# A change to a kernel

A Trainium2 kernel in raw Bass. Each change is traced through the code before it is run; then its result is given, and at the end why.

## The inputs

From the reference program:

~~~python
kernel_name = 'mk_gnn_preln_d1_gnn_r8_e1dc40'
_drawn_inputs = setup_inputs
def setup_inputs(seed: int=0):
    np.random.seed(seed)
    _w = jnp.asarray
    def _rec_inputs():
        import jax
        import jax.numpy as jnp
        _gk = jax.random.key(seed)
        x = -0.000202 + 1 * jax.random.normal(jax.random.fold_in(_gk, 1), (12500, 128), jnp.float32)
        src = jax.random.randint(jax.random.fold_in(_gk, 2), (200000,), 0, 12500, jnp.int32)
        dst = jax.random.randint(jax.random.fold_in(_gk, 3), (200000,), 0, 12500, jnp.int32)
        _o = jnp.argsort(dst, stable=True)
        src = src[_o]
        dst = dst[_o]
        edge_attr_128 = -8.16379e-05 + 0.999858 * jax.random.normal(jax.random.fold_in(_gk, 12), (200000, 128), jnp.float32)
        edge_weight = jax.random.uniform(jax.random.fold_in(_gk, 13), (200000,), jnp.float32, 0.0, 0.999998)
        return (x, src, dst, edge_attr_128, edge_weight)
    x, src, dst, edge_attr_128, edge_weight = _rec_inputs()
    def _L0_gnn_setup():
        import jax, jax.numpy as jnp
        import numpy as np
        N_NODES = 6250
        N_EDGES = 100000
        D = 128
        EPS = 1e-12
        key = jax.random.key(seed)
        ks = jax.random.split(key, 12)
        s = 1.0 / np.sqrt(D)
        return {'node_features': jax.random.normal(ks[0], (N_NODES, D), jnp.float32), 'edge_features': jax.random.normal(ks[1], (N_EDGES, D), jnp.float32), 'src': jax.random.randint(ks[2], (N_EDGES,), 0, N_NODES, jnp.int32), 'dst': jax.random.randint(ks[3], (N_EDGES,), 0, N_NODES, jnp.int32), 'edge_weight_raw': jax.random.uniform(ks[4], (N_EDGES,), jnp.float32), 'W_pool': jax.random.normal(ks[5], (D, D), jnp.float32) * s, 'b_pool': jnp.zeros((D,), jnp.float32), 'W1_self': jax.random.normal(ks[6], (D, D), jnp.float32) * s, 'W1_neigh': jax.random.normal(ks[7], (D, D), jnp.float32) * s, 'b1': jnp.zeros((D,), jnp.float32), 'W2_self': jax.random.normal(ks[8], (D, D), jnp.float32) * s, 'W2_neigh': jax.random.normal(ks[9], (D, D), jnp.float32) * s, 'b2': jnp.zeros((D,), jnp.float32)}
    _L0_gnn_all = _L0_gnn_setup()
    _L0_gnn_in = {k: v for k, v in _L0_gnn_all.items() if k in ('W_pool', 'b_pool', 'W1_self', 'W1_neigh', 'b1', 'W2_self', 'W2_neigh', 'b2')}
    del _L0_gnn_all
    return {'x': x, 'src': src, 'dst': dst, 'edge_attr_128': edge_attr_128, 'edge_weight': edge_weight, 'L0_gnn_W_pool': _L0_gnn_in['W_pool'], 'L0_gnn_b_pool': _L0_gnn_in['b_pool'], 'L0_gnn_W1_self': _L0_gnn_in['W1_self'], 'L0_gnn_W1_neigh': _L0_gnn_in['W1_neigh'], 'L0_gnn_b1': _L0_gnn_in['b1'], 'L0_gnn_W2_self': _L0_gnn_in['W2_self'], 'L0_gnn_W2_neigh': _L0_gnn_in['W2_neigh'], 'L0_gnn_b2': _L0_gnn_in['b2']}
def setup_inputs(seed=0):
    import zlib
    import numpy as np
    out = dict(_drawn_inputs(seed))
    spreads = {'L0_gnn_b_pool': (0.0, 0.8), 'L0_gnn_b1': (0.0, 0.8), 'L0_gnn_b2': (0.0, 0.1)}
    factors = {'edge_weight': 8.0, 'L0_gnn_W_pool': 8.0, 'L0_gnn_W1_neigh': 8.0, 'L0_gnn_W2_neigh': 8.0}
    for name, (base, spread) in spreads.items():
        noise = np.random.default_rng([zlib.crc32(name.encode()), seed]).standard_normal(out[name].shape)
        drawn = base * np.exp(spread * noise) if base else spread * noise
        out[name] = jnp.asarray(drawn.astype(out[name].dtype))
    for name, factor in factors.items():
        out[name] = (out[name] * factor).astype(out[name].dtype)
    return out
~~~

## The kernel

This version passes the check below. Parts that the changes do not touch are left out, as marked.

~~~python
from contextlib import ExitStack
import concourse.bass as bass
from concourse import mybir
P = 128
D = 128
N = 12500
E = 200000
NT = 98
NP = NT * P
TS = 1563
EP = TS * P
T = 16
NB = (TS + T - 1) // T
GT = 4
NGR = (NT + GT - 1) // GT
NG = 16
NX = 16
NS = 3
RW = D + 1
NRS = 3
K = 88
LOADS = [1, 1, 2, 4, 5, 6, 6]
NGX = NGR + K // GT
# ... lines 24 to 33 stand in the diff
NHOT = 4
def quad_steps(u):
    phase, t, n = QUADS[u]
    t = (t + n + 25) // 4 * 4
    while t % 16 == 8 or phase == 0 and any(t + i in XAT for i in range(4)):
        t += 4
    return range(t, t + 4)
def quad_mul(u):
    return QUADS[u][0] * TS + quad_steps(u)[-1] + 1
PICKS = {(phase, t + j * n // NJ): [] for phase, t, n in QUADS for j in range(NJ)}
for u, (phase, t, n) in enumerate(QUADS):
    for j in range(NJ):
        PICKS[phase, t + j * n // NJ].append((u, j))
SOURCES = {(phase, t // T - 3): u for u, (phase, t, n) in enumerate(QUADS)}
# ... lines 48 to 85 stand in the diff
    return XAT[t] if t in XAT else K + AT[t]
NEG = -1.0e38
TINY = 1e-12
ALU = mybir.AluOpType
ACT = mybir.ActivationFunctionType
F32 = mybir.dt.float32
BF16 = mybir.dt.bfloat16
I32 = mybir.dt.int32
TWO = 0x40000000
U8 = mybir.dt.uint8
def tiles_of(g):
    if g >= NGR:
        return range(NGR * GT + (g - NGR) * GT, NGR * GT + (g - NGR + 1) * GT)
    return range(g * GT, min(g * GT + GT, NT))
# ... lines 100 to 109 stand in the diff
assert max(OWN) + AHEAD < TS and OWN_FIRST > len(SPLIT) + AHEAD
def own_groups(b):
    return [g for g in range(3 * b, 3 * b + 3) if 0 <= g < NGR]
def own_load_block(g):
# ... lines 114 to 120 stand in the diff
    scan2 = nc.dram_tensor("scan2", (EP, D), F32).ap()
    own1tab = nc.dram_tensor("own1_tab", (NP, D), F32).ap()
    owntab = nc.dram_tensor("own_tab", (NP, D), F32).ap()
    codes = nc.dram_tensor("codes", (QN, 8 * P), BF16).ap()
    with ExitStack() as ctx:
        def sb(name, shape, dt=F32):
            return ctx.enter_context(nc.sbuf_tensor(name, shape, dt))
        def ps(name, shape, dt=F32):
            return ctx.enter_context(nc.psum_tensor(name, shape, dt))
        def sem(name):
            return ctx.enter_context(nc.semaphore(name))
# ... lines 132 to 140 stand in the diff
        TMP = S[:, NS - 1, :, :].rearrange("p t d -> p (t d)")[:, 0:TS]
        SRC = sb("SRC", [P, TS], I32)
        nh, nl = T * NT, T * P
        CP = sb("CP", [P, nh + nl])
        CUR = CP[:, 0:TS].bitcast(I32)
        PRV = CP[:, nh:nh + TS].bitcast(I32)
        HI = CP[:, 0:nh].bitcast(BF16).rearrange("p (k n t) -> p k n t", k=4, t=8)
        LO = CP[:, nh:nh + nl].bitcast(BF16).rearrange("p (k n t) -> p k n t", k=4, t=8)
        EW = sb("EW", [P, TS])
        M = sb("M", [P, TS])
        C = sb("C", [P, TS])
        WS = sb("WS", [P, TS])
        HL = sb("HL", [P, TS + 1])
        HB = HL[:, :].bitcast(BF16)[:, 0:TS]
        LB = HL[:, :].bitcast(BF16)[:, TS + 1:2 * TS + 1]
# ... lines 156 to 162 left out
        at = [0]
        def part(*shape):
# ... lines 165 to 167 left out
            at[0] += n
            assert at[0] <= K * D
            v = U[:, at[0] - n:at[0]]
# ... lines 171 to 175 left out
        LU = (K * D - at[0]) // (GT * P // 2) * GT
        LOU = U[:, at[0]:at[0] + LU * P // 2].bitcast(BF16).rearrange("p (n d) -> p n d", d=D)
# ... lines 178 to 192 left out
        qi = sb("qi", [P, 1], I32)
# ... lines 194 to 196 left out
        q = sb("q", [P, 1], I32)
        ac = sb("ac", [P, 1])
        eqf = sb("eqf", [P, 1])
        dg = S[:, NS - 1, :, :].rearrange("p t d -> p (t d)")[:, TS:TS + 2 * P].rearrange("p (k n) -> p k n", k=2)
# ... lines 201 to 205 left out
        iot = scr[:, :].bitcast(I32)
# ... lines 207 to 217 left out
        eidx = sb("eidx", [P, NT], I32)
# ... lines 219 to 225 left out
        ki = rn[:, :].bitcast(I32)
# ... lines 227 to 229 left out
        pR = [ps(f"pR{i}", [P, 512]) for i in range(2)]
# ... lines 231 to 243 left out
        s_st = sem("s_st")
        s_norm = sem("s_norm")
        s_tp = sem("s_tp")
        s_h0 = sem("s_h0")
        s_pm = sem("s_pm")
        s_feat = sem("s_feat")
        s_fst = [sem(f"s_fst{i}") for i in range(3)]
        s_v = sem("s_v")
        s_dg = sem("s_dg")
        s_bc = sem("s_bc")
# ... lines 254 to 263 stand in the diff
        s_ws = sem("s_ws")
        s_hl = sem("s_hl")
        s_m = sem("s_m")
        s_c = sem("s_c")
        s_sst = [sem(f"s_sst{i}") for i in range(NS)]
        s_oh = sem("s_oh")
        s_hist = sem("s_hist")
        s_hc = sem("s_hc")
        s_cum = sem("s_cum")
        s_e = sem("s_e")
# ... lines 274 to 291 left out
        s_hst = [sem(f"s_hst{i}") for i in range(3)]
        s_qt = sem("s_qt")
        s_qh = sem("s_qh")
        s_qp = sem("s_qp")
        s_qc = sem("s_qc")
        s_x2 = [sem(f"s_xx{i}") for i in range(3)]
        s_y = sem("s_y")
        s_si = [sem(f"s_si{i}") for i in range(2)]
        s_o2 = sem("s_o2")
        s_od = sem("s_od")
        s_ac = sem("s_ac")
        s_pq = sem("s_pq")
        s_qi = sem("s_qi")
# ... lines 305 to 311 stand in the diff
        def rows(tab, g):
            n = len(tiles_of(g))
            return tab[g * GT * P:(g * GT + n) * P, :].rearrange("(j p) d -> p j d", p=P)
        def uses(slot, n, of):
            return len(range(slot, of, n))
        def all_done(eng, sems, of, times=1):
            for i, s in enumerate(sems):
                eng.wait_ge(s, 16 * uses(i, len(sems), of) * times)
        def arrived(eng, sems, i, of=0, times=1):
            n = len(sems)
            eng.wait_ge(sems[i % n], 16 * (times * uses(i % n, n, of) + i // n + 1))
        iota2 = pC[:, :].bitcast(BF16).rearrange("p (n t) -> p n t", t=8)
        def bank(g):
            return g % 2 if g < NGR else 0
        def low_tile(phase, j):
            if phase == 0:
                return LO1[:, j, :]
            return LOU[:, j, :] if j < LU else LOH[:, j - LU, :]
        def third(phase, g, k):
            r = tiles_of(g)
            a, c = r[0], r[-1] + 1
            if k < 2:
                return AB[:, a:c, k, :]
# ... lines 335 to 340 stand in the diff
            second = (pR[0], pC)[QUADS[u][0]]
            return (pM[0][:, :, :].rearrange("p a b -> p (a b)"), second[:, :])[u % 2]
        def sources(phase):
            return (pR[1], pH)[phase][:, :]
        def raw(g):
            if g >= NGR:
                return XR[:, (g - NGR) * GT:(g - NGR + 1) * GT, :]
            return A[:, g * GT:g * GT + len(tiles_of(g)), :]
        def in_quad(bank, n):
            return bank[:, 0:n * P].rearrange("p (k n) -> p k n", k=n)
        def turned(g):
            return F[:, g % 3, :, :] if g >= NGR else raw(g)
        def projected(g):
            return raw(g) if g >= NGR else F[:, g % 3, 0:len(tiles_of(g)), :]
        def raw_arrived(eng, g):
            if g >= NGR:
                for i in range((g - NGR) * GT, (g - NGR + 1) * GT):
# ... lines 358 to 371 stand in the diff
            def load_x(g):
                sp.dma_start(X[:, g % 3, 0:len(tiles_of(g)), :], rows(x, g)).then_inc(s_x2[g % 3], 16)
            sp.dma_start(SRC[:, 0:K], src[:, 0:K]).then_inc(s_srcx, 16)
            g = 0
            for i, n in enumerate(LOADS):
                a, c = g * GT, min((g + n) * GT, NT)
                sp.dma_start(A[:, a:c, :], x[a * P:c * P, :].rearrange("(j p) d -> p j d", p=P)).then_inc(s_x[i], 16)
                g += n
                if i == 1:
                    sp.dma_start(W[:, 0, :], w_pool).then_inc(s_w, 16)
                    sp.dma_start(BB[:, :], b_pool.rearrange("(a d) -> a d", a=1).to_broadcast([P, D])).then_inc(s_bb, 16)
                if i == 3:
                    sp.dma_start(SRC[:, K:TS], src[:, K:TS]).then_inc(s_src, 16)
# ... lines 385 to 391 stand in the diff
            for i, w in enumerate((w1s, w1n, w2s, w2n)):
                sp.dma_start(W[:, i + 1, :], w).then_inc(s_b, 16)
            for g in range(NGR):
                sp.wait_ge(s_feat, g + 1)
# ... lines 396 to 418 stand in the diff
                    if (phase, b) in SOURCES:
                        load_sources(SOURCES[phase, b])
                    if phase == 0:
                        for g in own_groups(b - 3):
                            load_feat(g)
                        for g in own_groups(b - 1):
                            store_own1(g)
                    if phase:
                        for g in range(NGR):
                            if b == own_load_block(g):
# ... lines 429 to 438 stand in the diff
                    sp.dma_start(tab[:, r[0]:r[-1] + 1, :], SR[phase][:, b % NS, 0:len(r), 0:w])\
                        .then_inc(s_sst[b % NS], 16)
            def load_nodes(g):
                if g >= 3:
                    sp.wait_ge(s_qt, g - 2)
                sp.dma_start(RST[:, g % 3, 0:len(tiles_of(g)), :], rows(htab, g)).then_inc(s_ring[g % 3], 16)
            def store_own(g):
                sp.wait_ge(s_qc, g + 1)
                sp.dma_start(rows(owntab, g), F[:, g % 3, 0:len(tiles_of(g)), :]).then_inc(s_os[g % 3], 16)
            def load_own(g):
                sp.dma_start(RST[:, g % 3, 0:len(tiles_of(g)), :], rows(owntab, g)).then_inc(s_ring[g % 3], 16)
            def load_sources(u):
                phase = QUADS[u][0]
                if phase == 0:
                    sp.wait_ge(s_mul, max(t for t, i in XAT.items() if i * D < NT * P // 2 + 8 * P) + 1)
                else:
                    sp.wait_ge(s_hist, NB)
# ... lines 456 to 464 left out
            def load_feat(g):
# ... lines 466 to 468 left out
                sp.dma_start(raw(g), rows(feat, g)).then_inc(s_ring[g % 3], 16)
            def load_own1(g):
                if g >= 3:
                    sp.wait_ge(s_rst, g - 2)
                sp.dma_start(X[:, g % 3, 0:len(tiles_of(g)), :], rows(own1tab, g)).then_inc(s_ring[g % 3], 16)
# ... lines 474 to 477 left out
            for g in range(NGR):
                sp.wait_ge(s_hn, g + 1)
                sp.dma_start(rows(htab, g), A[:, g * GT:g * GT + len(tiles_of(g)), :])\
                    .then_inc(s_hst[g % 3], 16)
# ... lines 482 to 484 left out
            all_done(sp, s_os, NGR, 2)
# ... lines 486 to 489 left out
            for g in range(NGR):
                sp.wait_ge(s_y, g + 1)
                sp.dma_start(rows(out, g), F[:, g % 3, 0:len(tiles_of(g)), :]).then_inc(s_ost[g % 3], 16)
# ... lines 493 to 495 left out
            all_done(sp, s_ost, NGR)
        @block.gpsimd
        def _(pool):
# ... lines 499 to 503 left out
            pool.iota(qi[:, :], pattern=[[0, 1]], base=-1, channel_multiplier=TS).then_inc(s_cst, 1)
# ... lines 505 to 509 left out
            def gather(dst, table, idx, s):
                pool.indirect_dma_start(out=dst, out_offset=None, in_=table,
                                        in_offset=bass.IndirectOffsetOnAxis(ap=idx, axis=0)).then_inc(s, 16)
            def edge_phase(phase):
                table = (feat, htab)[phase]
                for t in [t for ph, t in GORD if ph == phase]:
                    n = slot_of(phase, t)
                    if n >= NG:
                        ph, before = GORD[n - NG]
                        pool.wait_ge(s_mul, ph * TS + before + 1)
                    c = column(t)
                    gather(G[:, n % NG, :], table, SRC[:, c:c + 1], s_g[n % NG])
            def fix_runs(phase):
                tab = (scan1, scan2)[phase]
                w = (RW, D)[phase]
                all_done(pool, s_sst, NB, phase + 1)
                if phase == 0:
                    pool.wait_ge(s_q, 1)
                gather(FR[:, 0:w], tab, q[:, 0:1], s_fg)
                pool.wait_ge(s_ff, phase + 1)
                pool.indirect_dma_start(out=tab, out_offset=bass.IndirectOffsetOnAxis(ap=q[:, 0:1], axis=0),
                                        in_=FR[:, 0:w], in_offset=None).then_inc(s_fs, 16)
                pool.wait_ge(s_fs, 16 * (phase + 1))
            def node_rows(phase):
                tab = (scan1, scan2)[phase]
# ... lines 535 to 537 left out
                for j in range(NT):
# ... lines 539 to 543 left out
                    gather(NR[:, g % NRS, j % GT, 0:w], tab, eidx[:, j:j + 1], s_n[j % (NRS * GT)])
            pool.wait_ge(s_srcx, 16)
            for t, i in XAT.items():
# ... lines 547 to 550 left out
            all_done(pool, s_fst, NGR)
# ... lines 552 to 554 left out
            all_done(pool, s_hst, NGR)
# ... lines 556 to 559 left out
        def _(act):
            def deviation(g):
                r = tiles_of(g)
# ... lines 563 to 565 left out
            def normalise(g):
                act.wait_ge(s_st, g + 1)
                for j in tiles_of(g):
# ... lines 569 to 573 left out
                act.activation(projected(g), projected(g), ACT.Relu).then_inc(s_feat, 1)
            act.wait_ge(s_v, 1)
            for i in range(NGR + 3):
                if i < NGR:
                    deviation(i)
                if 0 <= i - 1 < NGR:
                    normalise(i - 1)
                if 0 <= i - 3 < NGR:
                    rectify(i - 3)
# ... lines 583 to 616 stand in the diff
                else:
                    arrived(act, s_g, n)
                    v = G[:, n % NG, :]
                if t % 4 == 0 and (phase or t >= 8):
                    act.wait_ge(s_cmb, phase * TS + max(t - 4, 0))
                act.activation(scaled(t), v, ACT.Copy, scale=EW[:, t:t + 1]).then_inc(s_mul, 1)
                if (phase, t) in TAKEN:
                    u = TAKEN[phase, t]
# ... lines 625 to 638 stand in the diff
                    arrived(act, s_sst, b - NS)
                act.activation(S[:, b % NS, 0:len(r), D], WS[:, r[0]:r[-1] + 1], ACT.Copy).then_inc(s_wc, 1)
                if b == 1:
                    act.activation(HB[:, :], PRV, ACT.Copy)
                    act.activation(LB[:, :], CUR, ACT.Copy).then_inc(s_hl, 1)
                if 0 <= b - 1 < NGX - NGR:
                    deviation(NGR + b - 1)
                if 0 <= b - 2 < NGX - NGR:
                    normalise(NGR + b - 2)
                if 0 <= b - 5 < NGX - NGR:
                    rectify(NGR + b - 5)
            for g in range(NGR):
                r = tiles_of(g)
# ... lines 652 to 656 left out
                act.wait_ge(s_ssq, g + 1)
                act.activation(nr[:, r[0]:r[-1] + 1], ss[:, r[0]:r[-1] + 1], ACT.Sqrt).then_inc(s_nsq, 1)
                act.wait_ge(s_rn, g + 1)
                for j in r:
                    ins = act.activation(A[:, j, :], RST[:, g % 3, j % GT, :], ACT.Relu,
                                         scale=rn[:, j:j + 1])
                ins.then_inc(s_hn, 1)
            act.wait_ge(s_nt, NGR)
            all_done(act, s_hst, NGR)
# ... lines 666 to 671 stand in the diff
                            n = len(tiles_of(g))
                            act.wait_ge(s_qt, g + 1)
                            act.activation(NTT[:, g % 2, 0:n, :], in_quad(pR[0], n), ACT.Copy).then_inc(s_qh, 1)
        @block.vector
        def _(dve):
            chain = [0]
            def link(ins):
                chain[0] += 1
                ins.then_inc(s_v, 1)
# ... lines 681 to 683 left out
            def stats(g):
                raw_arrived(dve, g)
                for j in tiles_of(g):
                    ins = dve.bn_stats(st6[:, g % 2, j % GT, :], raw(g)[:, j % GT, :])
                link(ins)
                for j in tiles_of(g):
                    ins = dve.bn_aggr(mv[:, j, :], st6[:, g % 2, j % GT, :])
                ins.then_inc(s_var, 1)
            def scales(g):
                r = tiles_of(g)
# ... lines 694 to 698 left out
            def turn(g):
                dve.wait_ge(s_tp, g + 1)
                if g == NGR:
                    all_done(dve, s_fst, NGR)
                if g >= NGR + 3:
                    dve.wait_ge(s_pm, g - 2)
                dve.tensor_copy(turned(g), pT[bank(g)][:, 0:len(tiles_of(g)), :]).then_inc(s_h0, 1)
            def add_bias(g):
# ... lines 707 to 709 left out
                n = len(tiles_of(g))
# ... lines 711 to 713 left out
            for i in range(NGR + 3):
                if i < NGR:
                    stats(i)
                if 0 <= i - 1 < NGR:
                    scales(i - 1)
                if 0 <= i - 2 < NGR:
                    turn(i - 2)
                if 0 <= i - 3 < NGR:
                    add_bias(i - 3)
# ... lines 723 to 730 stand in the diff
                    link(dve.tensor_scalar(ints[:, 0:4 * P], ints[:, 4 * P:8 * P], P, None, ALU.add))
                    link(dve.tensor_scalar(ints, ints, 16, TWO, ALU.logical_shift_left, ALU.bitwise_or))
                    dve.tensor_copy(QB[0:QN, :], QX[0:QN, :]).then_inc(s_qe, 1)
            dve.wait_ge(s_ew, 16)
            dve.wait_ge(s_cst, 8)
            dve.wait_ge(s_c, 1)
            dve.wait_ge(s_qs, 16)
            def prelude():
                dve.tensor_copy(TMP[:, :], CUR[:, :])
                link(dve.tensor_copy(qb[:, :], qi[:, :]))
                dve.tensor_tensor(eqf[:, :], TMP[:, 0:1], TMP[:, TS - 1:TS], ALU.is_equal)
# ... lines 742 to 750 left out
                dve.tensor_scalar(kcode[:, :].bitcast(I32), ki[:, :].rearrange("p (j k) -> p j k", k=2)[:, :, 1],
                                  16, TWO, ALU.logical_shift_left, ALU.bitwise_or)
                dve.tensor_scalar(dg[:, 0, :], ident[:, :], ac[:, 0:1], None, ALU.mult)
                dve.tensor_scalar(dg[:, 1, :], ident[:, :], TMP[:, TS - 1:TS], None, ALU.mult).then_inc(s_dg, 1)
# ... lines 755 to 766 left out
            def combine(phase, t):
                b, i = t // T, t % T
                g = scaled(t)
                o = SR[phase][:, b % NS, i, 0:D]
                if i == 0 and b >= NS:
                    arrived(dve, s_sst, b - NS, phase * NB)
                elif i == 0 and phase:
                    dve.wait_ge(s_sst[b], 16 * uses(b, NS, NB))
                if t % 4 == 0:
                    dve.wait_ge(s_mul, phase * TS + min(t + 4, TS))
# ... lines 777 to 779 left out
                dve.wait_ge(s_cmb, phase * TS + t)
                prev = SR[phase][:, (t - 1) // T % NS, (t - 1) % T, 0:D]
# ... lines 782 to 802 left out
            def run_ends():
                dve.wait_ge(s_hist, NB)
# ... lines 805 to 827 left out
                dve.tensor_tensor(FR[:, 0:D], FR[:, 0:D], scr[:, :],
                                  (ALU.add, ALU.max)[phase == 0]).then_inc(s_ff, 1)
            def pick(u, j):
                phase, k = QUADS[u][0], u * NJ + j
                if j == 0:
                    arrived(dve, s_si, u)
                    dve.wait_ge(s_o2, k)
                    link(dve.tensor_copy(sources(phase), SE[phase][:, u % 2, :]))
                if k >= NHOT:
# ... lines 837 to 848 stand in the diff
                dve.tensor_tensor(raw(g), in_quad(pR[g % 2], n), BO[0][:, :].unsqueeze(1).to_broadcast([P, n, D]),
                                  ALU.add).then_inc(s_rc, 1)
            def keep_own(g):
                dve.wait_ge(s_qp, g + 1)
                if g >= 3:
                    arrived(dve, s_os, g - 3, NGR)
                n = len(tiles_of(g))
                dve.tensor_tensor(F[:, g % 3, 0:n, :], in_quad(pR[1], n),
                                  BO[1][:, :].unsqueeze(1).to_broadcast([P, n, D]), ALU.add).then_inc(s_qc, 1)
            def beside(b, i):
                if i == T - 1 and b == 0:
                    prelude()
                if i == 0 and b == H0:
                    dve.wait_ge(s_hl, 1)
                for k in hist_of(b):
                    if i == (3, 11)[k % 2]:
                        one_hots(k)
                if (b, i) == (HE + 1, 12):
                    run_ends()
                if (b, i) == (HE + 2, 6):
                    run_indices()
# ... lines 870 to 877 stand in the diff
                    stats(NGR + b - 1)
                if i == 7 and 0 <= b - 3 < NGX - NGR:
                    turn(NGR + b - 3)
                if i == 14 and 0 <= b - 4 < NGX - NGR:
                    add_bias(NGR + b - 4)
            for b in range(NB):
                for t in steps_of(b):
                    combine(0, t)
                    for u, j in PICKS.get((0, t), ()):
                        pick(u, j)
                    beside(b, t % T)
            carry(0)
            dve.wait_ge(s_od, K1)
            def node_scales(g):
                r = tiles_of(g)
# ... lines 893 to 899 left out
            def copy_rows(phase, g):
                n = len(tiles_of(g))
# ... lines 902 to 905 left out
            def add_scaled(phase, g, to):
                dve.wait_ge(s_mm, phase * NGR + g + 1)
                arrived(dve, s_ring, g, NGR, (1, 3)[phase])
                for j in tiles_of(g):
                    ins = dve.scalar_tensor_tensor(out=to[:, j % GT, :], in0=pM[g % 2][:, j % GT, :],
# ... lines 911 to 913 left out
            for i in range(NGR + 1):
# ... lines 915 to 919 left out
                if i < NGR:
                    node_scales(i)
                    copy_rows(0, i)
                if i >= 1:
                    r = tiles_of(i - 1)
                    c = slice(r[0], r[-1] + 1)
                    dve.wait_ge(s_nsq, i)
                    link(dve.tensor_scalar(nr[:, c], nr[:, c], TINY, None, ALU.max))
                    dve.reciprocal(rn[:, c], nr[:, c]).then_inc(s_rn, 1)
# ... lines 929 to 936 stand in the diff
                    pick(u, j)
            carry(1)
            for i in range(NGR + 1):
                if i >= 1:
                    g = i - 1
                    n = len(tiles_of(g))
                    link(add_scaled(1, g, pM[g % 2]))
                    arrived(dve, s_x2, g)
                    if g >= 3:
# ... lines 946 to 952 left out
        def _(pe):
            def project(o, lhs, w):
                return pe.matmul(o, lhs, W[:, w, :], start=True, stop=True)
            def turn(g):
# ... lines 957 to 959 left out
                for j in tiles_of(g):
                    ins = pe.transpose(pT[bank(g)][:, j % GT, :], raw(g)[:, j % GT, :], ident[:, :])
                ins.then_inc(s_tp, 1)
            def pool_features(g):
# ... lines 964 to 966 left out
                for j in tiles_of(g):
# ... lines 968 to 977 left out
            def histogram(k):
                pe.wait_ge(s_oh, k + 1)
                r = steps_of(k)
                for i, t in enumerate(r):
                    v = 2 * (k % 2) + i // 8
                    ins = pe.matmul(pH[:, 0:NT], LO[:, v, :, i % 8], HI[:, v, :, i % 8],
                                    start=(t == 0), stop=(t == TS - 1))
                ins.then_inc(s_hist, 1)
            def read_picked(u):
                pe.wait_ge(s_ac, u + 1)
                if u >= 1:
                    pe.wait_ge(s_mul, quad_mul(u - 1))
                for i in range(4):
                    ins = pe.transpose(pT[0][:, i, :], ROWS[QUADS[u][0]][:, i * P:(i + 1) * P], ident[:, :])
                ins.then_inc(s_pq, 1)
            def picks(phase, t):
                for u, j in PICKS.get((phase, t), ()):
# ... lines 995 to 1001 stand in the diff
                    for i in range(2):
                        hot = HOT[phase][:, k % NHOT, 4 * P * i:4 * P * (i + 1)]
                        v = 2 * j + i
                        pe.matmul(picked(u), AB[:, v, 0, :], hot, start=(v == 0), stop=False)
                        pe.matmul(picked(u), AB[:, v, 1, :], hot, start=False, stop=False)
                        ins = pe.matmul(picked(u), low_tile(phase, v), hot, start=False, stop=(v == NT - 1))
                    ins.then_inc(s_od, 1)
                if (phase, t) in READ:
                    read_picked(READ[phase, t])
            def project_own1(g):
                if g >= 2:
                    pe.wait_ge(s_rc, g - 1)
                n = len(tiles_of(g))
                for i, j in enumerate(tiles_of(g)):
                    ins = project(in_quad(pR[g % 2], n)[:, i, :], A[:, j, :], 1)
                ins.then_inc(s_rp, 1)
# ... lines 1018 to 1026 stand in the diff
                    if phase == 0:
# ... lines 1028 to 1034 stand in the diff
                    pe.wait_ge(s_dg, 1)
                    pe.matmul(pC[:, 0:P], ones[:, :], dg[:, 0, :], start=True, stop=True)
                    pe.matmul(pC[:, P:2 * P], ones[:, :], dg[:, 1, :], start=True, stop=True).then_inc(s_bc, 1)
                if 0 <= b - 3 < NGX - NGR:
                    turn(NGR + b - 3)
                if 0 <= b - 4 < NGX - NGR:
                    pool_features(NGR + b - 4)
                for g in own_groups(b):
# ... lines 1043 to 1050 stand in the diff
                    if t == T * (HE + 2):
                        pe.wait_ge(s_hc, 1)
                        pe.matmul(pC[:, 256:256 + NT], upper[:, :], deg[:, :], start=True, stop=True)
                        pe.matmul(pC[:, 0:NT], ones[:, :], deg[:, :], start=True,
                                  stop=True).then_inc(s_cum, 1)
            def carry(phase):
                pe.wait_ge(s_cmb, (phase + 1) * TS)
                last = TS - 1
                pe.transpose(pC[:, 0:P], SR[phase][:, last // T % NS, last % T, 0:D], ident[:, :]).then_inc(s_lt, 1)
                pe.wait_ge(s_cx, phase + 1)
                pe.transpose(pC[:, P:2 * P], CX[:, 0:P], ident[:, :]).then_inc(s_cp, 1)
            def node_stage(phase, read):
                for g in range(NGR):
                    k = phase * NGR + g
                    for j in tiles_of(g):
# ... lines 1066 to 1071 left out
                    for j in tiles_of(g):
# ... lines 1073 to 1077 left out
            def turn_own(g):
# ... lines 1079 to 1081 left out
                n = len(tiles_of(g))
                for i in range(n):
                    ins = pe.transpose(in_quad(pR[0], n)[:, i, :], RST[:, g % 3, i, :], ident[:, :])
                ins.then_inc(s_qt, 1)
            def project_own(g):
                pe.wait_ge(s_qh, g + 1)
                if g >= 1:
                    pe.wait_ge(s_qc, g)
                n = len(tiles_of(g))
                for i in range(n):
                    ins = project(in_quad(pR[1], n)[:, i, :], NTT[:, g % 2, i, :], 3)
# ... lines 1093 to 1099 stand in the diff
                    g = OWN[t + AHEAD]
                    if g < NGR:
                        turn_own(g)
                    if g >= 1:
# ... lines 1104 to 1110 stand in the diff
    import concourse.bacc as bacc
    from concourse.bass_utils import run_bass_kernel_spmd
    def filled(a, before, n, value):
        a = np.asarray(a)
        o = np.full((n,) + a.shape[1:], value, a.dtype)
        o[before:before + a.shape[0]] = a
        return o
    dstx = filled(dst, 1, EP + 1, N)
    dstx[0] = -1
# ... lines 1120 to 1127 stand in the diff
    arrays, args = {}, []
    for name, a in zip(_NAMES, given):
        a = np.ascontiguousarray(np.asarray(a))
        arrays[f"in_{name}"] = a
        args.append(nc.dram_tensor(f"in_{name}", a.shape, mybir.dt.from_np(a.dtype), kind="ExternalInput").ap())
    out = nc.dram_tensor("out_0", (NP, D), F32, kind="ExternalOutput").ap()
    build(nc, *args, out)
    r = run_bass_kernel_spmd(nc, [arrays], core_ids=[0])
    return r.results[0]["out_0"][:N]
~~~

## The check

Each version is built for the chip and then run in the instruction-level simulator with its race detector on. The run must end, and the outputs must be finite and agree with the reference within bounds. A version can fail by a data race, a semaphore race, a deadlock, NaN or inf, wrong values, a read of memory that it has not written, or a refusal by the build. The simulator fills memory that was never written with NaN and refuses most reads of bytes that still belong to an earlier tile.

## Change 1, to the kernel above

~~~diff
--- before.py
+++ after.py
@@ -24,10 +24,10 @@
 XAT = {128 + 6 * i: i for i in range(K)}
 SEQ = [t for t in range(TS) if t not in XAT]
 NJ = NT // 2
-SPL = 76
+SPL = 40
 SPL1 = 160
-Q1 = [(0, 568 + 68 * i, 68) for i in range(14)]
-Q2 = [(1, SPL + 62 * i, 62) for i in range(22)]
+Q1 = [(0, 568 + 64 * i, 64) for i in range(15)]
+Q2 = [(1, SPL + 59 * i, 59) for i in range(25)]
 QUADS = Q1 + Q2
 QN = len(QUADS)
 K1 = len(Q1) * NJ
@@ -48,38 +48,16 @@
 TAKEN = {(phase, t + n + 7): u for u, (phase, t, n) in enumerate(QUADS)}
 READ = {(phase, t + n + 11): u for u, (phase, t, n) in enumerate(QUADS)}
 SPLIT = [(g, k) for r in range(0, NGR, 2) for k in range(3) for g in range(r, min(r + 2, NGR))]
-SPLIT_AT = {gk: n for n, gk in enumerate(SPLIT)}
-assert len(SPLIT) < SPL
-SPLIT_STEPS = {SPL1 + 4 * n: n for n in range(len(SPLIT))}
+SPLIT_STEPS = [{n: SPL1 + 4 * n for n in range(len(SPLIT))}, {n: n // 2 for n in range(len(SPLIT))}]
+SPLIT_PLACES = [{t: [n for n in places if places[n] == t] for t in places.values()} for places in SPLIT_STEPS]
+assert max(SPLIT_PLACES[1]) < SPL
 PAT = {(QUADS[u][0], t): (u, i) for u in range(QN) for i, t in enumerate(quad_steps(u))}
-RL = 16
-CH = P // RL
-NGS = 2
-STEPS = (SEQ, range(TS))
-PER = 6.9
-RATE = 1.4
-def chunk_block(phase, c):
-    return STEPS[phase][int(PER * c)] // T
-def row_block(phase, m):
-    return (STEPS[phase][int(P * (m + 1) / RATE)] + 8 + T - 1) // T
-ROWT = [(phase, T * (chunk_block(phase, CH * k + CH - 1) + 2) + 9) for phase in range(2) for k in range(26)]
-ROWA = [(phase, T * row_block(phase, m) + 11) for phase in range(2) for m in range((15, 16)[phase])]
-RAT = {pt: k for k, pt in enumerate(ROWT)}
-AAT = {pt: m for m, pt in enumerate(ROWA)}
-NRT = [len([1 for ph, t in ROWT if ph == phase]) for phase in range(2)]
-NRA = [len([1 for ph, t in ROWA if ph == phase]) for phase in range(2)]
-ROWORD = ROWT
-ROWORDA = ROWA
-ORDER = [{t: n for n, t in enumerate(steps)} for steps in STEPS]
-BYROW = {**RAT, **AAT}
-assert all(t < TS and t not in XAT and (phase, t) not in PAT for phase, t in BYROW)
-assert len(BYROW) == len(RAT) + len(AAT) <= P
-GORD = [(0, t) for t in SEQ if (0, t) not in PAT and (0, t) not in BYROW] + \
-    [(1, t) for t in range(TS) if (1, t) not in PAT and (1, t) not in BYROW]
+GORD = [(0, t) for t in SEQ if (0, t) not in PAT] + [(1, t) for t in range(TS) if (1, t) not in PAT]
 SLOT = {pt: n for n, pt in enumerate(GORD)}
 AT = {t: n for n, t in enumerate(SEQ)}
 H0 = 3
 HE = 92
+HS = 34
 def slot_of(phase, t):
     return SLOT.get((phase, t))
 def column(t):
@@ -100,10 +78,10 @@
 def steps_of(b):
     return range(b * T, min(b * T + T, TS))
 def hist_of(b):
-    early = 2 * (30 - H0)
-    if b < 30:
+    early = 2 * (HS - H0)
+    if b < HS:
         return [k for k in (2 * (b - H0), 2 * (b - H0) + 1) if k >= 0]
-    return [k for k in range(early, NB) if 30 + (k - early) * (HE - 30) // (NB - early) == b]
+    return [k for k in range(early, NB) if HS + (k - early) * (HE - HS) // (NB - early) == b]
 AHEAD = 16
 OWN_FIRST, OWN_EACH = 120, 57
 OWN = {OWN_FIRST + OWN_EACH * g: g for g in range(NGR + 1)}
@@ -114,7 +92,7 @@
     return (OWN_FIRST + OWN_EACH * g - AHEAD) // T - 2
 def own_store_block(g):
     return (OWN_FIRST + OWN_EACH * (g + 1)) // T + 1
-def build(nc, x, src, srcq, srcr, dstx, ew, w_pool, b_pool, w1s, w1n, b1, w2s, w2n, b2, out):
+def build(nc, x, src, srcq, dstx, ew, w_pool, b_pool, w1s, w1n, b1, w2s, w2n, b2, out):
     feat = nc.dram_tensor("feat_tab", (NP, D), F32).ap()
     htab = nc.dram_tensor("h_tab", (NP, D), F32).ap()
     scan1 = nc.dram_tensor("scan1", (EP, RW), F32).ap()
@@ -132,9 +110,6 @@
         A = sb("A", [P, NT, D])
         AB = A[:, :, :].rearrange("p n d -> p (n d)").bitcast(BF16).rearrange("p (n k d) -> p n k d", k=2, d=D)
         G = sb("G", [P, NG, D])
-        GR = sb("GR", [P, NGS, D])
-        GA = sb("GA", [P, NGS, D])
-        IX = sb("IX", [P, P], I32)
         S = sb("S", [P, NS, T, RW])
         S2 = S[:, :, :, :].rearrange("p n t d -> p n (t d)")[:, :, 0:T * D].rearrange("p n (t d) -> p n t d", d=D)
         SR = (S, S2)
@@ -254,10 +229,6 @@
         s_q = sem("s_q")
         s_g = [sem(f"s_g{i}") for i in range(NG)]
         s_xg = [sem(f"s_xg{i}") for i in range(NX)]
-        s_row = [sem(f"s_row{i}") for i in range(NGS)]
-        s_arow = [sem(f"s_arow{i}") for i in range(NGS)]
-        s_ixl = sem("s_ixl")
-        s_ix = sem("s_ix")
         s_mul = sem("s_mul")
         s_cmb = sem("s_cmb")
         s_wc = sem("s_wc")
@@ -305,7 +276,7 @@
         s_qe = sem("s_qe")
         s_qs = sem("s_qs")
         s_sp = sem("s_sp")
-        s_sd = sem("s_sd")
+        s_sd = [sem(f"s_sd{i}") for i in range(2)]
         s_ring = [sem(f"s_ring{i}") for i in range(3)]
         s_os = [sem(f"s_os{i}") for i in range(3)]
         s_ost = [sem(f"s_ost{i}") for i in range(3)]
@@ -335,6 +306,9 @@
             if phase == 0:
                 return LO1[:, a:c, :]
             return LOU[:, a:c, :] if c <= LU else LOH[:, a - LU:c - LU, :]
+        def split_done(eng, phase, g, k):
+            before = phase * 3 * len(range(g % 2, NGR, 2))
+            eng.wait_ge(s_sd[g % 2], before + 3 * (g // 2) + k + 1)
         def scaled(t):
             return (pT, pM)[t // 4 % 2][1][:, t % 4, :]
         def picked(u):
@@ -358,14 +332,6 @@
                     arrived(eng, s_xg, i)
             else:
                 eng.wait_ge(s_x[max(i for i in range(len(LOADS)) if sum(LOADS[:i]) <= g)], 16)
-        flat = [tab.rearrange("n d -> (n d)").bitcast(U8) for tab in (feat, htab)]
-        def row_offsets(eng, k, p, name):
-            regs = [eng.alloc_register(f"{name}{k}_{p + r}") for r in range(RL)]
-            eng.load(regs, IX[k:k + 1, p:p + RL])
-            return regs
-        def fetch_row(eng, to, phase, reg, s):
-            at = eng.snap(reg, donate=True)
-            eng.dma_start(to.bitcast(U8), flat[phase][bass.ds(at, 4 * D)].rearrange("(a d) -> a d", a=1)).then_inc(s, 16)
         block = ctx.enter_context(nc.Block())
         @block.sync
         def _(sp):
@@ -385,7 +351,6 @@
                     sp.dma_start(CUR[:, :], dstx[1:EP + 1].rearrange("(p t) -> p t", p=P)).then_inc(s_dst, 16)
                     sp.dma_start(PRV[:, :], dstx[0:EP].rearrange("(p t) -> p t", p=P)).then_inc(s_dst, 16)
                     sp.dma_start(EW[:, :], ew.rearrange("(p t) -> p t", p=P)).then_inc(s_ew, 16)
-                    sp.dma_start(IX[:, :], srcr).then_inc(s_ixl, 16)
                     sp.dma_start(QX[0:QN, 4 * P:8 * P].bitcast(I32), srcq).then_inc(s_qi, 16)
             for i, b in enumerate((b1, b2)):
                 sp.dma_start(BO[i][:, :], b.rearrange("(a d) -> a d", a=1).to_broadcast([P, D])).then_inc(s_b, 16)
@@ -396,23 +361,9 @@
                 sp.dma_start(rows(feat, g), F[:, g % 3, 0:len(tiles_of(g)), :]).then_inc(s_fst[g % 3], 16)
             sp.wait_ge(s_qe, 1)
             sp.dma_start(codes, QB[0:QN, :]).then_inc(s_qs, 16)
-            ahead = []
-            def load_chunk(phase, c):
-                ahead[:] = row_offsets(sp, phase * NRT[0] + c // CH, c % CH * RL, "row")
-            def fetch_chunk(phase, c):
-                k, i = phase * NRT[0] + c // CH, c % CH
-                if i == 0 and k >= NGS:
-                    ph, before = ROWORD[k - NGS]
-                    sp.wait_ge(s_mul, ph * TS + before + 1)
-                for r in range(RL):
-                    p = i * RL + r
-                    fetch_row(sp, GR[p:p + 1, k % NGS, :], phase, ahead[r], s_row[k % NGS])
             def store_blocks(phase):
                 w = RW if phase == 0 else D
                 tab = (scan1 if phase == 0 else scan2).rearrange("(p t) d -> p t d", p=P)
-                if phase == 0:
-                    sp.wait_ge(s_ix, 1)
-                load_chunk(phase, 0)
                 all_done(sp, (s_fst, s_hst)[phase], NGR)
                 for b in range(NB):
                     r = steps_of(b)
@@ -429,10 +380,6 @@
                                 load_nodes(g)
                             if b == own_store_block(g):
                                 store_own(g)
-                    for c in [c for c in range(CH * NRT[phase]) if chunk_block(phase, c) == b]:
-                        fetch_chunk(phase, c)
-                        if c + 1 < CH * NRT[phase]:
-                            load_chunk(phase, c + 1)
                     sp.wait_ge(s_cmb, phase * TS + r[-1] + 1)
                     if phase == 0:
                         sp.wait_ge(s_wc, b + 1)
@@ -583,34 +530,12 @@
                 if i == 13:
                     act.wait_ge(s_m, 1)
                     act.activation(C[:, :], M[:, :], ACT.Identity, scale=-NEG, bias=neg[:, 0:1]).then_inc(s_c, 1)
-            ahead = []
-            def fetch_rows(phase, t):
-                if t not in ORDER[phase]:
-                    return
-                n = ORDER[phase][t]
-                for q in [q for q in range(int(RATE * n), int(RATE * (n + 1))) if q < P * NRA[phase]]:
-                    k, p = phase * NRA[0] + q // P, q % P
-                    if p == 0 and k >= NGS:
-                        ph, before = ROWORDA[k - NGS]
-                        act.wait_ge(s_mul, ph * TS + before + 1)
-                    if p % RL == 0:
-                        ahead[:] = row_offsets(act, len(RAT) + k, p, "arow")
-                    fetch_row(act, GA[p:p + 1, k % NGS, :], phase, ahead[p % RL], s_arow[k % NGS])
             def multiply(phase, t):
-                fetch_rows(phase, t)
                 n = slot_of(phase, t)
                 if (phase, t) in PAT:
                     u, i = PAT[phase, t]
                     act.wait_ge(s_pq, u + 1)
                     v = pT[0][:, i, :]
-                elif (phase, t) in RAT:
-                    k = RAT[phase, t]
-                    act.wait_ge(s_row[k % NGS], 16 * P * (k // NGS + 1))
-                    v = GR[:, k % NGS, :]
-                elif (phase, t) in AAT:
-                    k = AAT[phase, t]
-                    act.wait_ge(s_arow[k % NGS], 16 * P * (k // NGS + 1))
-                    v = GA[:, k % NGS, :]
                 elif n is None:
                     act.wait_ge(s_feat, NGR + XAT[t] // GT + 1)
                     v = XR[:, XAT[t], :]
@@ -625,14 +550,23 @@
                     act.wait_ge(s_od, (u + 1) * NJ)
                     act.wait_ge(s_pq, u)
                     act.activation(ROWS[phase], picked(u), ACT.Copy).then_inc(s_ac, 1)
+            def split(phase, t):
+                for n in SPLIT_PLACES[phase].get(t, ()):
+                    g, k = SPLIT[n]
+                    if g % 2 == 0:
+                        act.wait_ge(s_sp, phase * len(SPLIT) + n + 1)
+                        if phase == 0:
+                            act.wait_ge(s_mul, t + 1)
+                        act.activation(third(phase, g, k), in_quad(pR[0], len(tiles_of(g))),
+                                       ACT.Copy).then_inc(s_sd[0], 1)
             act.wait_ge(s_ew, 16)
             act.wait_ge(s_h0, NGR)
-            act.wait_ge(s_ix, 1)
             all_done(act, s_fst, NGR)
             for b in range(NB):
                 r = steps_of(b)
                 for t in r:
                     multiply(0, t)
+                    split(0, t)
                 if b == 0:
                     act.wait_ge(s_ws, 1)
                 if b >= NS:
@@ -666,6 +600,7 @@
             for b in range(NB):
                 for t in steps_of(b):
                     multiply(1, t)
+                    split(1, t)
                     if t in OWN:
                         g = OWN[t]
                         if g < NGR:
@@ -723,8 +658,6 @@
                 if i == 12:
                     dve.wait_ge(s_dst, 32)
                     dve.tensor_tensor(M[:, :], CUR[:, :], PRV[:, :], ALU.is_equal).then_inc(s_m, 1)
-                    dve.wait_ge(s_ixl, 16)
-                    dve.tensor_scalar(IX[:, :], IX[:, :], 9, None, ALU.logical_shift_left).then_inc(s_ix, 1)
                 if i == 14:
                     dve.wait_ge(s_qi, 16)
                     ints = QX[0:QN, :].bitcast(I32)
@@ -837,12 +770,14 @@
                     dve.wait_ge(s_od, max(phase * K1, k - NHOT + 1))
                 dve.tensor_scalar(HOT[phase][:, k % NHOT, :], sources(phase).bitcast(BF16), kcode[:, j:j + 1], None,
                                   ALU.is_equal).then_inc(s_o2, 1)
-            def split(phase, n):
-                g, k = SPLIT[n]
-                if n == 0 and phase:
-                    all_done(dve, s_hst, NGR)
-                dve.wait_ge(s_sp, phase * len(SPLIT) + n + 1)
-                dve.tensor_copy(third(phase, g, k), in_quad(pR[g % 2], len(tiles_of(g)))).then_inc(s_sd, 1)
+            def split(phase, t):
+                for n in SPLIT_PLACES[phase].get(t, ()):
+                    g, k = SPLIT[n]
+                    if g % 2:
+                        if (phase, g, k) == (1, 1, 0):
+                            all_done(dve, s_hst, NGR)
+                        dve.wait_ge(s_sp, phase * len(SPLIT) + n + 1)
+                        dve.tensor_copy(third(phase, g, k), in_quad(pR[1], len(tiles_of(g)))).then_inc(s_sd[1], 1)
             def add_own1(g):
                 dve.wait_ge(s_rp, g + 1)
                 n = len(tiles_of(g))
@@ -870,8 +805,7 @@
                 for n, g in enumerate(own_groups(b)):
                     if i == 4 * n + 2:
                         add_own1(g)
-                if T * b + i in SPLIT_STEPS:
-                    split(0, SPLIT_STEPS[T * b + i])
+                split(0, T * b + i)
                 if i == 1 and 0 <= b - 2 < NGX - NGR:
                     scales(NGR + b - 2)
                 if i == 5 and 0 <= b - 1 < NGX - NGR:
@@ -929,8 +863,7 @@
             dve.wait_ge(s_b, 96)
             for t in range(TS):
                 combine(1, t)
-                if t < len(SPLIT):
-                    split(1, t)
+                split(1, t)
                 if OWN.get(t, 0) >= 1:
                     keep_own(OWN[t] - 1)
                 for u, j in PICKS.get((1, t), ()):
@@ -995,7 +928,8 @@
                     k = u * NJ + j
                     if k == 0:
                         pe.wait_ge(s_add, NGX)
-                        pe.wait_ge(s_sd, len(SPLIT))
+                        split_done(pe, 0, NGR - 1, 2)
+                        split_done(pe, 0, NGR - 2, 2)
                     if j == 0 and u >= 2:
                         pe.wait_ge(s_ac, u - 1)
                     pe.wait_ge(s_o2, k + 1)
@@ -1018,9 +952,8 @@
             def split(phase, n):
                 g, k = SPLIT[n]
                 o = in_quad(pR[g % 2], len(tiles_of(g)))
-                done = phase * len(SPLIT)
                 if k:
-                    pe.wait_ge(s_sd, done + SPLIT_AT[g, k - 1] + 1)
+                    split_done(pe, phase, g, k - 1)
                     pe.matmul(o, nident[:, :], third(phase, g, k - 1), start=False, stop=True,
                               skip_group_check=True).then_inc(s_sp, 1)
                 else:
@@ -1028,7 +961,7 @@
                         pe.wait_ge(s_rc, NGR)
                         arrived(pe, s_ring, g)
                     if g >= 2:
-                        pe.wait_ge(s_sd, done + SPLIT_AT[g - 2, 2] + 1)
+                        split_done(pe, phase, g - 2, 2)
                     pe.matmul(o, ident[:, :], raw(g), start=True, stop=True).then_inc(s_sp, 1)
             for b in range(NB):
                 if b == 1:
@@ -1043,8 +976,8 @@
                     project_own1(g)
                 for t in steps_of(b):
                     picks(0, t)
-                    if t in SPLIT_STEPS:
-                        split(0, SPLIT_STEPS[t])
+                    for n in SPLIT_PLACES[0].get(t, ()):
+                        split(0, n)
                     for k in hist_of(b):
                         if t % T == (7, 15)[k % 2]:
                             histogram(k)
@@ -1093,7 +1026,8 @@
                 ins.then_inc(s_qp, 1)
             for n in range(len(SPLIT)):
                 split(1, n)
-            pe.wait_ge(s_sd, 2 * len(SPLIT))
+            split_done(pe, 1, NGR - 1, 2)
+            split_done(pe, 1, NGR - 2, 2)
             for t in range(TS):
                 picks(1, t)
                 if t + AHEAD in OWN:
@@ -1104,7 +1038,7 @@
                         project_own(g - 1)
             carry(1)
             node_stage(1, s_y)
-_NAMES = ["x", "src", "srcq", "srcr", "dstx", "ew", "w_pool", "b_pool", "w1s", "w1n", "b1", "w2s", "w2n", "b2"]
+_NAMES = ["x", "src", "srcq", "dstx", "ew", "w_pool", "b_pool", "w1s", "w1n", "b1", "w2s", "w2n", "b2"]
 def kernel(x, src, dst, edge_attr_128, edge_weight, L0_gnn_W_pool, L0_gnn_b_pool, L0_gnn_W1_self,
            L0_gnn_W1_neigh, L0_gnn_b1, L0_gnn_W2_self, L0_gnn_W2_neigh, L0_gnn_b2):
     import numpy as np
@@ -1120,8 +1054,7 @@
     order = sorted(range(TS), key=column)
     srcs = filled(src, 0, EP, 0).reshape(P, TS)
     srcq = np.stack([srcs[:, list(quad_steps(u))].T.reshape(-1) for u in range(QN)])
-    srcr = filled(np.stack([srcs[:, t] for _, t in BYROW]), 0, P, 0)
-    given = [filled(x, 0, NP, 0), srcs[:, order], srcq, srcr, dstx, filled(edge_weight, 0, EP, 0),
+    given = [filled(x, 0, NP, 0), srcs[:, order], srcq, dstx, filled(edge_weight, 0, EP, 0),
              L0_gnn_W_pool, L0_gnn_b_pool, L0_gnn_W1_self, L0_gnn_W1_neigh, L0_gnn_b1,
              L0_gnn_W2_self, L0_gnn_W2_neigh, L0_gnn_b2]
     nc = bacc.Bacc("TRN2", target_bir_lowering=False, num_devices=1)
~~~

### Trace

1. The hunks in order.
- Constants: SPL 76→40; Q1 becomes 15 quads of 64 steps and Q2 25 quads of 59.
- SPLIT_AT goes. SPLIT_STEPS and SPLIT_PLACES become one table per phase. All RL/ROWT/ROWA row machinery goes, and GORD takes those steps back.
- hist_of: 30 becomes HS = 34.
- build loses srcr. Buffers GR, GA and IX go, with semaphores s_row, s_arow, s_ixl and s_ix.
- s_sd becomes two semaphores, and split_done is added.
- SP: the IX load and the row fetches go.
- ACT: fetch_rows goes, with the two branches of multiply. A split for even g is added after multiply in both phases.
- DVE: the IX shift goes, and split handles odd g only.
- PE: waits on s_sd become split_done, and phase 0 walks SPLIT_PLACES[0].
- Host: srcr leaves _NAMES and `given`.

2. Build-time sizes. NGR = (98+3)//4 = 25. SPLIT has 75 entries: n=0 (0,0), 1 (1,0), 2 (0,1), 3 (1,1), 4 (0,2), 5 (1,2), 6 (2,0); the last are 72, 73, 74 = (24,0), (24,1), (24,2). Phase 1 places are n//2, at most 37, so `assert max(SPLIT_PLACES[1]) < SPL` holds. QN = 40 and QX has room for the slice 0:QN as long as its partition count allows; 40 is below 128. Last quads: Q1 starts at 1464, ends at 1528, and quad_steps gives 1552..1555; Q2 starts at 1456, ends at 1515, and gives 1540..1543. Both lie below TS = 1563. Nothing here stops the build.

3. Removal of the row steps. Are the steps that used GR and GA still served? GORD now holds every step outside PAT, so slot_of returns a slot and multiply takes the G branch. Pool's edge_phase walks the same GORD. `act.wait_ge(s_ix, 1)` goes together with its only printed producer. No printed line still names ROWORD, RAT or ORDER.

4. split_done counts. For odd g, 12 groups give 36 increments per phase; for even g, 13 groups give 39. In phase 1, (1,0) on s_sd[1] asks for 36+0+0+1 = 37. In phase 0, (24,2) asks for 0+36+2+1 = 39 on s_sd[0]. Each semaphore has one incrementing engine, so the counts match exactly.

5. Phase 0 schedule. Place n is step 160+4n. ACT does n=0 at 160, n=2 at 168, n=4 at 176; DVE does n=1 at 164 and n=3 at 172. Before n=4, PE issues n=3, which waits for n=1. DVE's n=1 follows combine(0,164), which waits for s_mul 168, that is multiply 167. ACT has issued that before its step 168, so n=4 at 176 is not in its way. A middle trip, n=40 at step 320, has the same spacing. The last, n=74, is at step 456, and Q1's first pick at 568 comes later. Phase 0 moves.

6. Phase 1 has the ACT order `multiply(1, t)` then `split(1, t)`, with two entries per step. ACT's stream is: multiply 0, split n=0; multiply 1, split n=2; multiply 2, split n=4; multiply 3, split n=6. DVE's stream is: combine(1,0), split n=1; combine(1,1), split n=3. PE issues all of `for n in range(len(SPLIT)): split(1, n)` in order before any pick of phase 1.

7. Can DVE reach n=1? combine(1,0) has `if t % 4 == 0: dve.wait_ge(s_mul, phase * TS + min(t + 4, TS))`, which is TS+4. The only printed increment of s_mul is one per multiply, so TS+4 needs multiply(1,3).

8. Can ACT reach multiply(1,3)? Its stream has split n=0, 2 and 4 in front of it.
- n=0 waits for s_sp 76; PE's n=0 gives it.
- PE n=1 needs no split_done, since g=1 is below 2. PE n=2 waits for ACT's n=0. So ACT's n=2, waiting for 78, passes.
- n=4 waits for s_sp 80, the increment of PE's n=4.
- PE must first pass n=3, that is (1,1): `split_done(pe, phase, g, k - 1)` asks s_sd[1] ≥ 37.
- That 37th increment is DVE's split n=1.

The ring closes: DVE combine(1,0) → ACT multiply(1,3) → ACT split n=4 → PE n=3 → DVE split n=1 → after DVE combine(1,0). No engine skips a wait in its own stream. The Trainium skill's TensorE page allows only weight loads to be pulled ahead, while matmuls stay in program order, so PE cannot issue n=4 before n=3.

9. Was this ring in the old code? There every split was on DVE and ACT's multiplies waited for none of them, so combine(1,0) got TS+4 freely. The move of the even groups onto ACT creates it.

10. Another place: SOURCES is keyed by `(phase, t // T - 3)`. With SPL = 40 the first phase 1 quad, u=15, gets 40//16 − 3 = −1; with 76 it was 1. SP's loop tests `(phase, b) in SOURCES` for b from 0, so load_sources(15) is never called on a printed line. pick(15,0) at step 40 does `arrived(dve, s_si, u)`, asking s_si[1] ≥ 16*(15//2+1) = 128, against 7 loads = 112 from the odd quads of phase 0. The next odd load, u=17, starts at t=158 and so is at b=6, past SP's wait for s_cmb of block 2, which needs step 40 and later. DVE would stop there too. Lines 456-464 of load_sources are left out but cannot call it for u=15 in block −1.

11. Data order on the new ACT reads: ACT reads pR[0] only after s_sp, and PE writes it again only after split_done, so bank pR[0] is handed over both ways. third(1,0,0) overwrites AB storage on ACT; the phase 1 multiply loop is preceded by `all_done(act, s_hst, NGR)`, so the table stores of A are complete.

12. Weighing. Phase 0 completes on the printed lines. At the start of phase 1 the ring of step 8 stops ACT, DVE and PE on every schedule; the missing source load of step 10 would stop the run later even without it. No certain race or bad value was found ahead of that. The forecast is a deadlock.

Verdict before the run: it deadlocks (chance of passing: 3 in 100).

### Result

The version deadlocked.

~~~text
DeadlockException: Deadlock detected!
simulate(): machine quiescent with 44 timeline(s) still parked — deadlock:
  core 0 I-18329: parked on SemWait { wait: SyncWait { sync_type: semaphore, id: 227, ant_name: Some("s_sp"), wait_mode: sem_ge_imm, wait_value: Some(80), wait_reg: None }, receive_overhead_ns: 8 }
  core 0 I-29410: parked on SemWait { wait: SyncWait { sync_type: semaphore, id: 163, ant_name: Some("s_mul"), wait_mode: sem_ge_imm, wait_value: Some(1567), wait_reg: None }, receive_overhead_ns: 7 }
  core 0 I-44170: parked on SemWait { wait: SyncWait { sync_type: semaphore, id: 229, ant_name: Some("s_sd1"), wait_mode: sem_ge_imm, wait_value: Some(37), wait_reg: None }, receive_overhead_ns: 29 }
[cut]
~~~

## Trying a fix

Steps 7 and 8 found it: ACT waits for `s_sp` 80, DVE for `s_mul` 1567, PE for `s_sd1` 37. Even groups need a later place than odd ones, (24,1) included. Step 10's skipped load of quad 15 also needs block 0.

~~~diff
--- before.py
+++ after.py
@@ -45,9 +45,10 @@
     for j in range(NJ):
         PICKS[phase, t + j * n // NJ].append((u, j))
-SOURCES = {(phase, t // T - 3): u for u, (phase, t, n) in enumerate(QUADS)}
+SOURCES = {(phase, max(t // T - 3, 0)): u for u, (phase, t, n) in enumerate(QUADS)}
 TAKEN = {(phase, t + n + 7): u for u, (phase, t, n) in enumerate(QUADS)}
 READ = {(phase, t + n + 11): u for u, (phase, t, n) in enumerate(QUADS)}
 SPLIT = [(g, k) for r in range(0, NGR, 2) for k in range(3) for g in range(r, min(r + 2, NGR))]
-SPLIT_STEPS = [{n: SPL1 + 4 * n for n in range(len(SPLIT))}, {n: n // 2 for n in range(len(SPLIT))}]
+SPLIT_STEPS = [{n: SPL1 + 4 * n for n in range(len(SPLIT))},
+               {n: n // 2 + 1 - g % 2 for n, (g, k) in enumerate(SPLIT)}]
 SPLIT_PLACES = [{t: [n for n in places if places[n] == t] for t in places.values()} for places in SPLIT_STEPS]
 assert max(SPLIT_PLACES[1]) < SPL
~~~

ACT's split 2m now follows multiply m+1. It needs DVE's split 2m-3 at step m-2, which needs multiplies through at most m+1, so the ring opens at every place. Splits 72, 73 and 74 stay ordered at 37, 37 and 38, below SPL. Quad 15 loads at block 0 after the `s_hst` waits. The left-out lines of `load_sources` and the aliased storage could still hide a wait or a race. Chance of passing: 80 in 100.

The patched version passed the check.

The run confirms that both phases now end with correct values, on the simulator only (not run on a chip). The patch cures the fault: ACT's even-group splits run one step later, while every split, its engine and the places of the odd groups stay as in the change. The even groups do not strictly need a later place than the odd ones, as the try says: with one place per split, `n`, and `SPL` = 76, both as before the change (with `SPL` = 40 the assert on `SPLIT_PLACES[1]` would fail), ACT's split 4 would follow multiply 4 and DVE's split 1 would need only multiplies through 3. The load at block 0 rests on left-out lines of `load_sources`, as the forecast says. The `max` hunk was not tested alone, so its need is not proven by the run.

## Why change 1 failed

The deciding rule comes from the code's semaphore counts and in-order streams; the Trainium skill's PSUM page adds that ScalarE and VectorE queues are strict FIFO. In the kernel before the change every split ran on DVE, so no ACT multiply followed one in ACT's own stream. The second rule is that a load keyed to a block that the loop never visits is never issued, so its wait can be met only if other increments fill the count; here the next one on `s_si[1]` stands behind SP's wait for `s_cmb` of block 2. A chip would hang likewise (not run).

The trace in hindsight. The forecast was right, and step 8 decided it. One sentence of step 3 is too wide: `GORD` does not hold every step outside `PAT`, since `SEQ` leaves out the 88 `XAT` steps of phase 0, which take the `n is None` branch; the old row steps were never among them, so step 3's conclusion stands. Step 9 names only half of the cause: the move onto ACT closes the ring only together with the denser places `n // 2`, which put split 4 before multiply 3. Step 10's skipped load is real on the printed lines, by its own arithmetic. The failing run stopped before it, so the stop that it would cause was not seen; the patched version removes it with `max(t // T - 3, 0)`. Step 10 leaned on left-out lines for the 16 per load, and step 2 guessed at the rows of `QX`.

To carry over. When work with its own wait moves onto another engine's in-order stream, walk the first trips of all engines together and check that no wait placed there stands before an increment that its own producer needs. When a loop's start constant shrinks, recompute the keys derived from it, such as `t // T - 3`, for values below the loop's first index.
